# A change to a kernel

A Trainium2 kernel in raw Bass. Each change is traced through the code before it is run; then its result is given, and at the end why.

## The inputs

From the reference program:

~~~python
kernel_name = 'mk_sandwich_d1_jaxref_r8_3e604d'
~~~

The reference program's inputs, by name, type and shape:

~~~text
L0_attn_x: float32 [16, 512, 128]
L0_attn_Wr: float32 [128, 128]
L0_attn_Wk: float32 [128, 128]
L0_attn_Wv: float32 [128, 128]
L0_attn_Wo: float32 [128, 128]
L0_attn_r_mu: float32 [128]
L0_attn_k_mu: float32 [128]
L0_attn_v_mu: float32 [128]
L0_attn_w: float32 [128]
L0_attn_u: float32 [128]
L0_ffn_gate_W: float32 [8, 128]
L0_ffn_w1_e: float32 [8, 128, 512]
L0_ffn_w3_e: float32 [8, 128, 512]
L0_ffn_w2_e: float32 [8, 512, 128]
L0_ffn_w1_s: float32 [8, 128, 64]
L0_ffn_w3_s: float32 [8, 128, 64]
L0_ffn_w2_s: float32 [8, 64, 128]
~~~

## The kernel

This version passes the check below. Parts that the changes do not touch are left out, as marked.

~~~python
from contextlib import ExitStack
import concourse.bass as bass
from concourse import mybir
F32 = mybir.dt.float32
F32R = mybir.dt.float32r
BF16 = mybir.dt.bfloat16
I32 = mybir.dt.int32
ALU = mybir.AluOpType
ACT = mybir.ActivationFunctionType
AX_X = mybir.AxisListType.X
P = 128
EPS = 1e-5
LOWEST = -3.0e38
CONSTS = 23
def wait(eng, sem, value):
    if isinstance(value, int) and value <= 0:
        return
    eng.wait_ge(sem, value)
class Own:
    def __init__(self, eng, sem, per, step, passed=None):
        self.eng, self.sem, self.per, self.base, self.n, self.passed = eng, sem, per, step * per, 0, passed
    def did(self, ins):
        self.n += 1
        ins.then_inc(self.sem, 1)
    def settle(self):
        self.eng.wait_ge(self.sem, self.base + self.n)
        if self.passed is not None:
            self.eng.sem_inc(self.passed, 1)
    def end(self):
        assert self.n == self.per, (self.n, self.per)
def pipeline(eng, count, skew, step):
    first, last = skew + skew % 2 + 2, count - count % 2
    for t in range(first):
        step(t, t % 2, t // 2)
    with eng.Fori(0, (last - first) // 2) as i:
        for par in range(2):
            step(2 * i + (first + par), par, i + first // 2)
    for t in range(last, count + skew):
# ... lines 39 to 44 stand in the diff
    E, _, F = w1_d.shape
    NS, _, FS = w1s_d.shape
    J = T // P
    C = F // P
    SEL = 2
    TOK = NB * T
    assert D == P and NS * FS == F and NB % 2 == 0 and T == F == 512
    REGION = TOK + P
    SLOTS = SEL * TOK // P + E
    ROWS = E * REGION + E * P
    XW = D + 2
# ... lines 56 to 59 left out
    ys_d = nc.dram_tensor("ys_rows", [SEL * TOK, D], F32, kind="Internal").ap()
    ys_t = ys_d.rearrange("(b j p k) d -> b p j (k d)", p=P, j=J, k=SEL)
    xfT_d = nc.dram_tensor("xfT_batches", [NB * P, T], F32, kind="Internal").ap()
    with ExitStack() as ctx:
# ... lines 64 to 69 left out
        bank = [ctx.enter_context(nc.psum_tensor(f"bank{n}", [P, 512], F32)) for n in range(8)]
# ... lines 71 to 79 left out
        mix_w = sb("mix_w", [P, 3, 2, P])
        woT = sb("woT", [P, P])
        gateT = sb("gateT", [P, E])
# ... lines 83 to 88 left out
        grow = sb("grow", [P, T])
        ident = sb("ident", [P, P])
# ... lines 91 to 94 left out
        cnt = sb("cnt", [P, T])
# ... lines 96 to 98 left out
        xn = sb("xn", [P, J, D])
        xT = sb("xT", [P, 2, T + 2])
        ek = sb("ek", [P, 2, T])
        enk = sb("enk", [P, 2, T])
        th = sb("th", [P, 2, T])
        ekv = sb("ekv", [P, T])
        Aprev = sb("Aprev", [P, T])
        Bprev = sb("Bprev", [P, T])
        ekcnt = sb("ekcnt", [P, 2, T])
        vb = sb("vb", [P, T])
# ... lines 109 to 111 left out
        xf = sb("xf", [P, 2, J, XW])
        xfT = sb("xfT", [P, 2, T])
# ... lines 114 to 117 left out
        rstd, nbias = sb("rstd", [P, 2, 2 * J]), sb("nbias", [P, 2, 2 * J])
# ... lines 119 to 122 left out
        ldiff = sb("ldiff", [P, J, E])
        expl = sb("expl", [P, 2, J * E])
# ... lines 125 to 180 left out
        x_in, stage_in, xfT_out, scattered = sem2("x_in"), sem2("stage_in"), sem2("xfT_out"), sem2("scattered")
        hi_ready, lo_ready = sem("hi_ready"), sem("lo_ready")
        ln13_stats, ln13_rstd = sem("ln13_stats"), sem("ln13_rstd")
        ln2_stats, ln2_rstd = sem("ln2_stats"), sem("ln2_rstd")
        xn_ready, xT_psum, xT_ready = sem("xn_ready"), sem("xT_psum"), sem("xT_ready")
        rk_psum, v_psum, exps_ready = sem("rk_psum"), sem("v_psum"), sem("exps_ready")
        ekcnt_ready, y_ready, attn_psum, an_ready = sem("ekcnt_ready"), sem("y_ready"), sem("attn_psum"), sem("an_ready")
        xf_ready, xfT_psum, xfT_ready = sem("xf_ready"), sem("xfT_psum"), sem("xfT_ready")
        logits_psum, ldiff_ready, expl_ready = sem("logits_psum"), sem("ldiff_ready"), sem("expl_ready")
        both_ready, rank_psum, idx_ready = sem("both_ready"), sem("rank_psum"), sem("idx_ready")
# ... lines 191 to 201 left out
        own = {k: sem("own_" + k) for k in ("stats1", "stats3", "aggr", "mix", "ln2", "res", "route", "place", "table", "pool13", "pool2",
                                            "acc", "fln", "poolf")}
        act_passed, pool_passed, dve_passed = sem("act_passed"), sem("pool_passed"), sem("dve_passed")
        block = ctx.enter_context(nc.Block())
        ps_xT, ps_xfT, ps_r, ps_k, ps_attn, ps_small = (bank[n] for n in (0, 1, 2, 3, 6, 7))
        ps_v = (bank[4], bank[5])
        ps_logits = ps_small[:, 0:J * E]
# ... lines 209 to 212 left out
        def xcols(b):
            v = x_all[:, b, :] if isinstance(b, int) else x_all[:, bass.ds(b, 1), :].rearrange("p a n -> p (a n)")
            return v.rearrange("p (j d) -> p j d", d=D)
        @block.sync
        def _(sp):
            for n, wd in enumerate((Wr_d, Wk_d, Wv_d, Wo_d)):
                sp.dma_start(raw[:, n, :], wd).then_inc(w_small, 16)
            for b in range(2):
                sp.dma_start(xcols(b), x_t[b]).then_inc(x_in[b], 16)
            sp.dma_start(gate_raw[:, :], gate_d).then_inc(w_small, 16)
            for n, vd in enumerate((rmu_d, kmu_d, vmu_d)):
                sp.dma_start(mu[:, n:n + 1], vd.rearrange("(d a) -> d a", a=1)).then_inc(w_small, 16)
            sp.dma_start(wvec[:, :], w_d.rearrange("(d a) -> d a", a=1)).then_inc(w_small, 16)
            sp.dma_start(uvec[:, :], u_d.rearrange("(d a) -> d a", a=1)).then_inc(w_small, 16)
            for b in range(2, NB):
                sp.wait_ge(x_in[b % 2], 16 * (b // 2))
                sp.dma_start(xcols(b), x_t[b]).then_inc(x_in[b % 2], 16)
                if b == 5:
                    sp.dma_start(w2[:, :, :, :], w2_d.rearrange("e (c f) d -> f e c d", f=P)).then_inc(w_big, 16)
            def mix(t, par, half):
                if within(t, 2 * E):
                    wait(sp, lo_ready, t - 1)
                    src = (w3_d if par else w1_d)[half if isinstance(half, int) else bass.ds(half, 1)]
# ... lines 236 to 247 stand in the diff
                  .then_inc(stage_in[n], 16)
            sp.dma_start(w2s[:, :, :], w2s_d.rearrange("n f d -> (n f) d").rearrange("(c f) d -> f c d", f=P)).then_inc(w_big, 16)
            sp.wait_ge(table_ready, 1)
            for q in range(2):
                sp.wait_ge(scattered[q], NB // 2 * SEL * J * 16)
            sp.wait_ge(padded, (E + 1) * 16)
            def load_slot(k, par, half):
                wait(sp, xsT_psum, k - 1)
                wait(sp, row_known, k - 1)
                row = sp.value_load(slot_row[0:1, k:k + 1] if isinstance(k, int) else slot_row[0:1, bass.ds(k, 1)],
                                    min_val=0, max_val=ROWS - P)
                sp.dma_start(xs[:, par, :], xs_d[bass.ds(row, P), :]).then_inc(xs_in[par], 16)
            pipeline(sp, SLOTS, 0, load_slot)
            for q in range(2):
                sp.wait_ge(xfT_out[q], NB // 2 * 16)
            def carry(b, par, half):
                if within(b, NB):
                    wait(sp, fxT_ready, b - 1)
                    sp.dma_start(fxT[:, par, :], xfT_d[b * P:(b + 1) * P, :] if isinstance(b, int)
                                 else xfT_d[bass.ds(b * P, P), :]).then_inc(f_in[par], 16)
                    if isinstance(b, int) and b == 0:
                        for q in range(2):
                            sp.wait_ge(ys_out[q], SLOTS // 2 * 16)
                    wait(sp, shared_used, b - 1)
                    src = ys_t[b] if isinstance(b, int) else ys_t[bass.ds(b, 1)].rearrange("a p j d -> p (a j) d")
                    sp.dma_start(y2[:, par, :, :], src).then_inc(y2_in[par], 16)
                if within(b - 2, NB):
                    o = b - 2
                    sp.wait_ge(res_ready, b - 1)
                    dst = out_t[o] if isinstance(o, int) else out_t[bass.ds(o, 1)].rearrange("a p j d -> p (a j) d")
                    sp.dma_start(dst, res[:, par, :].rearrange("p (j d) -> p j d", d=D)).then_inc(out_done[par], 16)
            pipeline(sp, NB, 2, carry)
            for q in range(2):
                sp.wait_ge(out_done[q], NB // 2 * 16)
        @block.gpsimd
        def _(pool):
            g = nc.gpsimd
            g.memset(ident[:, :], 0.0).then_inc(consts0, 1)
# ... lines 286 to 300 left out
            numbers(cnt[:, 1:T], [[1, T - 1]])
# ... lines 302 to 306 left out
            for q in range(2):
                numbers(xf[:, q, :, D], [[2 * P, J]], base=2 * T * (q - 2), per_partition=2)
            pool.wait_ge(consts0, 2)
            const(g.affine_select(out=ident[:, :], in_=ident[:, :], compare_op=ALU.not_equal, fill=1.0, base=0,
# ... lines 311 to 313 left out
            assert n == CONSTS
            pool.wait_ge(consts, CONSTS)
            def rsqrt(me, stats_sem, count, ve, nm, rs, nb, done, width):
                pool.wait_ge(stats_sem, count)
                pool.sem_inc(pool_passed, 1)
                me.did(g.tensor_tensor(rs, ve, mhalf[:, 0:width], ALU.pow))
                me.settle()
# ... lines 321 to 350 stand in the diff
                                        zrow[:, :], None).then_inc(padded, 16)
            pool.dma_start(xs_d[E * REGION:ROWS, :].rearrange("(a p) d -> p a d", p=P),
                           zrow[:, :].rearrange("p (a d) -> p a d", a=1).to_broadcast([P, E, XW])).then_inc(padded, 16)
            def spread(k, par, half):
                pool.wait_ge(ys_ready, k + 1)
                pool.sem_inc(pool_passed, 1)
                pool.indirect_dma_start(ys_d[:, :], bass.IndirectOffsetOnAxis(ap=yrow[:, par:par + 1], axis=0),
                                        ys[:, par, :], None, bounds_check=SEL * TOK - 1, oob_is_err=False)\
                    .then_inc(ys_out[par], 16)
            pipeline(pool, SLOTS, 0, spread)
            def last_norm(b, par, half):
                if within(b, NB):
                    rsqrt(Own(pool, own["poolf"], 1, b, pool_passed), fstats, b + 1,
                          veps2[:, :], nmean2[:, :], rstd2[:, :], nbias2[:, :], frstd, J)
            pipeline(pool, NB, 0, last_norm)
        @block.scalar
        def _(act):
            s = nc.scalar
            act.wait_ge(w_small, 160)
            s.activation(eu[:, :], uvec[:, :], ACT.Exp).then_inc(setup_act, 1)
            act.wait_ge(setup_dve, 2)
            s.activation(decay[:, :], wfull[:, :], ACT.Exp, scale=-1.0).then_inc(setup_act, 1)
            s.activation(grow[:, :], wfull[:, :], ACT.Exp).then_inc(setup_act, 1)
            act.wait_ge(consts, CONSTS)
            def norm(dst, src, rs, nb):
                for j in range(J):
# ... lines 377 to 435 stand in the diff
            act.wait_ge(y_ready, NB)
            act.wait_ge(v_psum, NB)
            def tile(k, par, half):
                if within(k - 1, SLOTS):
                    act.wait_ge(g_psum, k)
                    wait(act, h_ready, k - 1)
                    s.activation(sg, ps_g[:, :], ACT.Silu).then_inc(silu_ready, 1)
                if within(k, SLOTS):
                    act.wait_ge(xsT_psum, k + 1)
                    wait(act, u_psum, k - 1)
                    s.activation(xsTh[:, par, :], ps_xsT[:, 0:P], ACT.Copy).then_inc(xsTh_ready, 1)
                if within(k - 2, SLOTS):
                    act.wait_ge(hT_psum, k - 1)
                    wait(act, y_psum, k - 3)
                    s.activation(hT[:, par, :], ps_hT[:, :], ACT.Copy).then_inc(hT_ready, 1)
                if within(k - 3, SLOTS):
# ... lines 452 to 454 left out
                    if not isinstance(k, int):
# ... lines 456 to 458 left out
                    s.activation(ys[:, q, :], ps_y[:, 0:D], ACT.Copy).then_inc(ys_ready, 1)
# ... lines 460 to 462 left out
            def shared(t, par, half):
                def silu(c):
                    act.wait_ge(fgu_psum, C * t + (c + 1))
                    wait(act, fh_ready, C * t + (c - 1))
                    s.activation(fsg[:, c % 2, :], ps_fg[c % 2][:, :], ACT.Silu).then_inc(fsilu, 1)
                if within(t, NB):
                    act.wait_ge(f_in[par], 16 * half + 16)
                    wait(act, fgu_psum, C * (t - 1))
                    s.activation(fxTh[:, par, :], fxT[:, par, :], ACT.Copy).then_inc(fxTh_ready, 1)
                    for c in range(C):
                        silu(c)
                if within(t - 1, NB):
                    act.wait_ge(frstd, t)
                    wait(act, res_ready, t - 1)
                    norm(lambda j: fn[:, j, :], acc2, rstd2, nbias2).then_inc(fn_ready, 1)
            pipeline(act, NB, 1, shared)
        @block.tensor
        def _(pe):
            p = nc.tensor
            pe.wait_ge(w_small, 160)
            pe.wait_ge(consts, CONSTS)
            for n in range(4):
                p.transpose(bank[0][:, n * P:(n + 1) * P], raw[:, n, :], ident[:, :])
# ... lines 486 to 537 stand in the diff
                p.matmul(dst, lh, rl, start=False, stop=False)
                return p.matmul(dst, lh, rh, start=False, stop=True)
            pe.wait_ge(w_big, 32)
            pe.wait_ge(lo_ready, 2 * E)
            pe.wait_ge(table_ready, 1)
            def expert(k):
                return pe.value_load(slot_ei[0:1, k:k + 1] if isinstance(k, int) else slot_ei[0:1, bass.ds(k, 1)],
# ... lines 545 to 547 left out
            def tile(k, par, half):
                def up(dst, e, n):
                    at = bass.ds(e * (2 * F) + n * F, F)
                    return split(dst[:, :], (xsTh[:, 1 - par, :], xsTl[:, 1 - par, :]), (w13hf[:, at], w13lf[:, at]))
                if within(k - 1, SLOTS):
                    e = expert(k - 1)
                    pe.wait_ge(xsT_ready, k)
                    wait(pe, silu_ready, k - 1)
                    up(ps_g, e, 0).then_inc(g_psum, 1)
                if within(k, SLOTS):
                    pe.wait_ge(xs_in[par], 16 * half + 16)
                    wait(pe, xsT_ready, k)
                    p.transpose(ps_xsT[:, 0:P], xs[:, par, 0:D], ident[:, :]).then_inc(xsT_psum, 1)
                if within(k - 2, SLOTS):
                    pe.wait_ge(h_ready, k - 1)
                    wait(pe, hT_ready, k - 2)
                    for c in range(C):
                        last = p.transpose(ps_hT[:, c * P:(c + 1) * P], h[:, par, c * P:(c + 1) * P], ident[:, :])
                    last.then_inc(hT_psum, 1)
                if within(k - 1, SLOTS):
                    up(ps_u, e, 1).then_inc(u_psum, 1)
                if within(k - 3, SLOTS):
                    e3 = expert(k - 3)
                    pe.wait_ge(hT_ready, k - 2)
                    wait(pe, ys_ready, k - 3)
                    for c in range(C):
                        last = p.matmul(ps_y[:, 0:D], hT[:, 1 - par, c * P:(c + 1) * P],
                                        w2f[:, bass.ds(e3 * F + c * D, D)], start=(c == 0), stop=(c == C - 1))
                    last.then_inc(y_psum, 1)
# ... lines 577 to 579 left out
            def shared(t, par, half):
                def up(c):
                    wait(pe, fh_ready, C * t + (c - 1))
                    x = (fxTh[:, par, :], fxTl[:, par, :])
                    for n, dst in enumerate((ps_fg, ps_fu)):
                        last = split(dst[c % 2][:, :], (sh_h[:, n, c * P:(c + 1) * P], sh_l[:, n, c * P:(c + 1) * P]), x)
                    last.then_inc(fgu_psum, 1)
                def down(b, q, c):
                    pe.wait_ge(fh_ready, C * b + (c + 1))
                    if c == 0:
                        wait(pe, shared_used, b - 1)
                    for j in range(J):
                        last = p.matmul(ps_sh[q][:, j * P:(j + 1) * P], fh[:, c % 2, j * P:(j + 1) * P], w2s[:, c, :],
                                        start=(c == 0 and j == 0), stop=(c == C - 1), skip_group_check=True)
                    last.then_inc(down_done, 1)
# ... lines 595 to 603 left out
            pipeline(pe, NB, 1, shared)
        @block.vector
        def _(dve):
# ... lines 607 to 611 left out
            v.tensor_scalar(wfull[:, :], wfull[:, :], wvec[:, 0:1], None, ALU.add).then_inc(setup_dve, 1)
            v.tensor_scalar(omu[:, :], mu[:, :], -1.0, 1.0, ALU.mult, ALU.add).then_inc(setup_dve, 1)
            dve.wait_ge(setup_dve, 3)
            dve.wait_ge(turned, 1)
            for n in range(3):
                src = bank[0][:, n * P:(n + 1) * P]
                v.tensor_scalar(mix_w[:, n, 0, :], src, mu[:, n:n + 1], None, ALU.mult).then_inc(setup_dve, 1)
                v.tensor_scalar(mix_w[:, n, 1, :], src, omu[:, n:n + 1], None, ALU.mult).then_inc(setup_dve, 1)
            v.tensor_scalar(woT[:, :], bank[0][:, 3 * P:4 * P], 0.5, None, ALU.mult).then_inc(setup_dve, 1)
            v.tensor_copy(gateT[:, :], bank[1][:, 0:E]).then_inc(setup_dve, 1)
            dve.wait_ge(setup_act, 3)
# ... lines 623 to 629 stand in the diff
                aggr = Own(dve, own["aggr"], 1, t)
                mix = Own(dve, own["mix"], 6, b)
                ln2 = Own(dve, own["ln2"], J + 1, b)
                rsd = Own(dve, own["res"], 1, b)
                route = Own(dve, own["route"], 10, c)
                place = Own(dve, own["place"], 10, c)
                one, two = (chosen[:, k, :].rearrange("p (j e) -> p j e", e=E) for k in range(SEL))
                logits = ps_logits.rearrange("p (j e) -> p j e", e=E)
                best = xf[:, cp, :, D + 1]
                def low():
                    dve.wait_ge(hi_ready, t + 1)
                    if isinstance(half, int):
                        hi, lo = w13h[:, half, par, :], w13l[:, half, par, :]
                    else:
# ... lines 644 to 654 stand in the diff
                    mix.did(v.tensor_tensor(vb[:, :], ekv[:, :], Bprev[:, :], ALU.mult))
                def m_aprev():
                    mix.did(v.tensor_tensor_scan(Aprev[:, 2:T], decay[:, 1:T - 1], ekv[:, 1:T - 1], 0.0,
# ... lines 658 to 665 stand in the diff
                                                   op0=ALU.mult, op1=ALU.add))
# ... lines 667 to 678 stand in the diff
                    ln2.settle()
                    dve.sem_inc(dve_passed, 1)
                    for j in range(J):
                        last = v.bn_aggr(mv2[:, j, :], st2[:, j, :])
                    ln2.did(last)
# ... lines 684 to 709 stand in the diff
                    route.did(v.tensor_tensor(one, cand[:, :, :], over(best), ALU.is_equal))
                def r_rest():
                    route.settle()
                    route.did(v.scalar_tensor_tensor(out=rest[:, :, :], in0=one, scalar=LOWEST, in1=ldiff[:, :, :],
                                                     op0=ALU.mult, op1=ALU.add))
                def r_rmax():
                    route.settle()
                    route.did(v.tensor_reduce(rmax[:, :], rest[:, :, :], AX_X, ALU.max))
                def r_cand2():
                    route.settle()
                    route.did(v.tensor_tensor(cand2[:, :, :], rest[:, :, :], over(rmax[:, :]), ALU.is_equal))
                def r_cand3():
                    route.settle()
                    route.did(v.tensor_tensor(cand3[:, :, :], cand2[:, :, :], first[:, :, :], ALU.mult))
                def r_best2():
                    route.settle()
                    route.did(v.tensor_reduce(cbest2[:, :], cand3[:, :, :], AX_X, ALU.max))
                def r_two():
                    route.settle()
                    route.did(v.tensor_tensor(two, cand3[:, :, :], over(cbest2[:, :]), ALU.is_equal))
                def r_both():
                    route.settle()
                    route.end()
                    v.tensor_tensor(both[:, :], chosen[:, 0, :], chosen[:, 1, :], ALU.add).then_inc(both_ready, 1)
# ... lines 734 to 740 stand in the diff
                    place.did(v.tensor_scalar(xf[:, cp, :, D], xf[:, cp, :, D], float(2 * 2 * T), None, ALU.add))
                    place.settle()
# ... lines 743 to 749 stand in the diff
                def p_gates2():
                    place.settle()
                    place.did(v.tensor_tensor(nextrow[:, :], ps_total, nextrow[:, :], ALU.add))
                    eight = slice(c * 8, c * 8 + 8) if isinstance(c, int) else bass.ds(c * 8, 8)
                    place.did(v.scalar_tensor_tensor(
                        out=gates_all[:, eight].rearrange("p (k j) -> p k j", k=SEL), in0=gsum[:, :, :], scalar=0.5,
                        in1=zinv[:, :].rearrange("p (a j) -> p a j", a=1).to_broadcast([P, SEL, J]),
                        op0=ALU.mult, op1=ALU.mult))
                def p_pick():
                    place.did(v.tensor_tensor(picked[:, :, :].rearrange("p (k j) e -> p k (j e)", k=SEL), chosen[:, :, :],
                                              twice(rank[:, :, :].rearrange("p j e -> p (j e)")), ALU.mult))
                def p_rows():
                    place.settle()
                    place.did(v.tensor_reduce(posf[:, :], picked[:, :, :], AX_X, ALU.add))
                    place.settle()
# ... lines 765 to 771 stand in the diff
                        rsd.settle()
                        rsd.end()
                        dve.sem_inc(dve_passed, 1)
                    stats3.did(v.bn_stats(st[:, J + j, :], xcols(b)[:, j, :]))
                def run(has, *parts):
                    if has:
                        for part in parts:
                            part() if callable(part) else part[0](*part[1:])
                run(has_b, m_ekv, m_bprev, m_vb, m_aprev, m_cnt, m_wkv, m_y)
                if within(t, 2 * E):
                    low()
                if has_a:
                    dve.wait_ge(x_in[par], 16 * half + 16)
# ... lines 785 to 808 stand in the diff
                    if has_b:
# ... lines 810 to 816 stand in the diff
                            last = v.bn_aggr(mv[:, par, j, :], st[:, j, :])
                    aggr.did(last)
# ... lines 819 to 825 stand in the diff
                dc.settle()
            for n in range(2):
                dve.wait_ge(hi_ready, 2 * E + n + 1)
                v.tensor_tensor(sh_l[:, n, :], stage[:, n, :], sh_h[:, n, :].bitcast(F32), ALU.subtract).then_inc(lo_ready, 1)
            dve.wait_ge(w_big, 32)
            do(v.tensor_scalar(w2s[:, :, :], w2s[:, :, :], 0.5 / NS, None, ALU.mult))
            dve.wait_ge(own["place"], NB * 10)
            do(v.tensor_scalar(padrow[:, :], nextrow[:, :], lane[:, 0:1], None, ALU.add))
# ... lines 834 to 838 left out
            do(v.tensor_reduce(tnum[:, :], tedge[:, :, :], AX_X, ALU.add))
            dc.did(v.tensor_tensor_scan(tend[:, :], one8[:, :], tnum[:, :], 0.0, ALU.mult, ALU.add))
            do(v.tensor_scalar(tjump[:, :], tnum[:, :], -float(P), float(REGION), ALU.mult, ALU.add))
# ... lines 842 to 844 left out
            dc.did(v.tensor_reduce(slot_n[:, :], past[:, :, :].rearrange("p e n -> p n e"), AX_X, ALU.add))
# ... lines 846 to 852 left out
            v.scalar_tensor_tensor(out=slot_row[:, :], in0=slotno[:, :], scalar=float(P), in1=slot_r[:, :],
                                   op0=ALU.mult, op1=ALU.add).then_inc(table_ready, 1)
            def tile(k, par, half):
# ... lines 856 to 859 left out
                if within(k - 1, SLOTS):
                    dve.wait_ge(silu_ready, k)
                    dve.wait_ge(u_psum, k)
                    wait(dve, hT_psum, k - 2)
                    v.tensor_tensor(h[:, 1 - par, :], ps_u[:, :], sg, ALU.mult).then_inc(h_ready, 1)
# ... lines 865 to 871 left out
                if within(k, SLOTS):
                    dve.wait_ge(xs_in[par], 16 * half + 16)
                    wait(dve, yrow_ready, k - 1)
                    ne = slot_ne[:, k:k + 1] if isinstance(k, int) else slot_ne[:, bass.ds(k, 1)]
                    v.scalar_tensor_tensor(out=row[:, par:par + 1], in0=xs[:, par, D + 1:D + 2], scalar=ne,
                                           in1=xs[:, par, D:D + 1], op0=ALU.not_equal, op1=ALU.add).then_inc(row_known, 1)
            pipeline(dve, SLOTS, 3, tile)
            dve.wait_ge(ys_ready, SLOTS)
            def combine(t, par, half):
                b, q = t - 1, 1 - par
                acc_own = Own(dve, own["acc"], 3 * J + 1, b)
                has, has_b = within(t, NB), within(b, NB)
# ... lines 884 to 886 left out
                def hidden(c):
                    dve.wait_ge(fsilu, C * t + (c + 1))
                    wait(dve, down_done, C * t + (c - 1))
                    v.tensor_tensor(fh[:, c % 2, :], ps_fu[c % 2][:, :], fsg[:, c % 2, :], ALU.mult).then_inc(fh_ready, 1)
# ... lines 891 to 895 left out
                if has_b:
                    dve.wait_ge(down_done, C * t)
                    dve.wait_ge(y2_in[q], 8 * (b - (1 - par)) + 16 if not isinstance(b, int) else 16 * (b // 2) + 16)
                    wait(dve, fn_ready, t - 1)
# ... lines 900 to 911 left out
                if has_b:
                    acc_own.settle()
                    dve.sem_inc(dve_passed, 1)
# ... lines 915 to 918 left out
                if has_b:
                    acc_own.settle()
                    dve.sem_inc(dve_passed, 1)
                    for j in range(J):
                        last = v.bn_aggr(mv2[:, j, :], st2[:, j, :])
# ... lines 924 to 926 left out
                    v.tensor_scalar(veps2[:, :], mv2[:, :, 1], EPS, None, ALU.add).then_inc(shared_used, 1)
                    v.tensor_scalar(nmean2[:, :], mv2[:, :, 0], -1.0, None, ALU.mult).then_inc(fstats, 1)
# ... lines 929 to 957 left out
~~~

## The check

Each version is built for the chip and then run in the instruction-level simulator with its race detector on. The run must end, and the outputs must be finite and agree with the reference within bounds. A version can fail by a data race, a semaphore race, a deadlock, NaN or inf, wrong values, a read of memory that it has not written, or a refusal by the build. The simulator fills memory that was never written with NaN and refuses most reads of bytes that still belong to an earlier tile. The race detector takes semaphore waits and drains, with what follows from them, as order. Queue order serves between TensorE's matmuls and transposes, except in the row-tile case below; on another engine it does not order a compute instruction's write after an earlier compute instruction's read, whatever the distance. It also counts as data races, when nothing orders them, two engines on one PSUM bank and 32-partition quadrant, reads included; two matmuls from different row tiles of one tiling mode into one bank and quadrant; and two Pool instructions in which different Q7 cores both read or both write the same 16 partitions, the cores being counted from each operand's start partition. A wait on an engine's compute instruction covers its earlier compute instructions. Most reads of SBUF or PSUM bytes last written under another tensor's name are refused, padding included.

## Change 1, to the kernel above

~~~diff
--- before.py
+++ after.py
@@ -39,6 +39,11 @@
         step(t, t % 2, t // 2)
 def within(t, count):
     return not isinstance(t, int) or 0 <= t < count
+def wait_turns(eng, sems, amount, n, par):
+    if isinstance(n, int):
+        wait(eng, sems[par], amount * (n // 2))
+    else:
+        eng.wait_ge(sems[par], amount // 2 * (n - par))
 def build(nc, x_d, Wr_d, Wk_d, Wv_d, Wo_d, rmu_d, kmu_d, vmu_d, w_d, u_d,
           gate_d, w1_d, w3_d, w2_d, w1s_d, w3s_d, w2s_d, out_d):
     NB, T, D = x_d.shape
@@ -236,12 +241,12 @@
                     if not isinstance(half, int):
                         src = src.rearrange("a d f -> d (a f)")
                     sp.dma_start(stage[:, par, :], src).then_inc(stage_in[par], 16)
-                if within(t - 3, NB):
-                    b, q = t - 3, 1 - par
-                    sp.wait_ge(xfT_ready, t - 2)
-                    sp.dma_start(xfT_d[b * P:(b + 1) * P, :] if isinstance(b, int) else xfT_d[bass.ds(b * P, P), :],
-                                 xfT[:, q, :]).then_inc(xfT_out[q], 16)
-            pipeline(sp, NB, 3, mix)
+                c = t - 4
+                if within(c, NB):
+                    sp.wait_ge(xfT_ready, c + 1)
+                    sp.dma_start(xfT_d[c * P:(c + 1) * P, :] if isinstance(c, int) else xfT_d[bass.ds(c * P, P), :],
+                                 xfT[:, par, :]).then_inc(xfT_out[par], 16)
+            pipeline(sp, NB, 4, mix)
             sp.wait_ge(lo_ready, 2 * E)
             for n, wd in enumerate((w1s_d, w3s_d)):
                 sp.dma_start(stage[:, n, :].rearrange("p (n f) -> p n f", f=FS), wd.rearrange("n d f -> d n f"))\
@@ -321,30 +326,32 @@
                 g.tensor_tensor(nb, nm, rs, ALU.mult).then_inc(done, 1)
                 me.end()
             def step(t, par, half):
-                def scatter(k, b, q):
-                    for j in range(J):
+                m, b, c, d = t - 2, t - 3, t - 4, t - 5
+                def scatter(k, js, q):
+                    for j in js:
                         pool.indirect_dma_start(
                             xs_d[:, :], bass.IndirectOffsetOnAxis(ap=idx[:, q, k * J + j:k * J + j + 1], axis=0),
                             xf[:, q, j, :], None).then_inc(scattered[q], 16)
-                if within(t - 2, NB):
-                    rsqrt(Own(pool, own["pool2"], 1, t - 2, pool_passed), ln2_stats, t - 1,
+                if within(b, NB):
+                    rsqrt(Own(pool, own["pool2"], 1, b, pool_passed), ln2_stats, b + 1,
                           veps2[:, :], nmean2[:, :], rstd2[:, :], nbias2[:, :], ln2_rstd, J)
-                if within(t - 4, NB):
-                    scatter(1, t - 4, par)
-                if within(t, NB + 2):
+                if within(m, NB):
+                    pool.wait_ge(exps_ready, m + 1)
+                    pool.sem_inc(pool_passed, 1)
+                    wait(pool, y_ready, m - 1)
+                    pool.sem_inc(pool_passed, 1)
+                    g.tensor_tensor(ekcnt[:, par, :], ek[:, par, :], cnt[:, :], ALU.mult).then_inc(ekcnt_ready, 1)
+                if within(d, NB):
+                    scatter(1, range(1, J), 1 - par)
+                if within(t, NB + 3):
                     rsqrt(Own(pool, own["pool13"], 1, t, pool_passed), ln13_stats, t + 1,
                           veps[:, par, :], nmean[:, par, :], rstd[:, par, :], nbias[:, par, :], ln13_rstd, 2 * J)
-                if within(t - 1, NB):
-                    pool.wait_ge(exps_ready, t)
+                if within(c, NB):
+                    pool.wait_ge(idx_ready, c + 1)
                     pool.sem_inc(pool_passed, 1)
-                    wait(pool, y_ready, t - 2)
-                    pool.sem_inc(pool_passed, 1)
-                    g.tensor_tensor(ekcnt[:, 1 - par, :], ek[:, 1 - par, :], cnt[:, :], ALU.mult).then_inc(ekcnt_ready, 1)
-                if within(t - 3, NB):
-                    pool.wait_ge(idx_ready, t - 2)
-                    pool.sem_inc(pool_passed, 1)
-                    scatter(0, t - 3, 1 - par)
-            pipeline(pool, NB, 4, step)
+                    scatter(0, range(J), par)
+                    scatter(1, range(1), par)
+            pipeline(pool, NB, 5, step)
             pool.wait_ge(pads_ready, 1)
             for e in range(E):
                 pool.indirect_dma_start(xs_d[:, :], bass.IndirectOffsetOnAxis(ap=padidx[:, e:e + 1], axis=0),
@@ -377,59 +384,48 @@
                     last = s.activation(dst(j), src[:, j, :], ACT.Identity, bias=nb[:, j:j + 1], scale=rs[:, j:j + 1])
                 return last
             def step(t, par, half):
+                m, b, c = t - 2, t - 3, t - 4
+                if within(m, NB):
+                    act.wait_ge(ln13_rstd, m + 1)
+                    wait(act, xT_psum, m)
+                    act.sem_inc(act_passed, 1)
+                    norm(lambda j: xn[:, j, :], xcols(m), rstd[:, par, 0:J], nbias[:, par, 0:J]).then_inc(xn_ready, 1)
                 if within(t, 2 * E):
                     act.wait_ge(stage_in[par], 16 * half + 16)
                     act.sem_inc(act_passed, 1)
                     s.activation(w13h[:, half, par, :] if isinstance(half, int)
                                  else w13h[:, bass.ds(half, 1), par, :].rearrange("p a f -> p (a f)"),
                                  stage[:, par, :], ACT.Copy).then_inc(hi_ready, 1)
-                if within(t - 3, NB):
-                    b, q = t - 3, 1 - par
+                if within(m, NB):
+                    act.wait_ge(xT_psum, m + 1)
+                    wait(act, v_psum, m - 1)
+                    s.activation(xT[:, par, 2:T + 2], ps_xT[:, :], ACT.Copy).then_inc(xT_ready, 1)
+                if within(c, NB):
                     act.wait_ge(ln13_rstd, t)
-                    if not isinstance(t, int):
-                        act.wait_ge(scattered[q], SEL * J * 8 * (t - 3 - (1 - par)))
-                    elif b >= 2:
-                        act.wait_ge(scattered[q], SEL * J * 16 * (b // 2))
+                    wait_turns(act, scattered, SEL * J * 16, c, par)
                     act.sem_inc(act_passed, 1)
-                    norm(lambda j: xf[:, q, j, 0:D], xcols(b), rstd[:, q, J:2 * J], nbias[:, q, J:2 * J])\
+                    norm(lambda j: xf[:, par, j, 0:D], xcols(c), rstd[:, 1 - par, J:2 * J], nbias[:, 1 - par, J:2 * J])\
                         .then_inc(xf_ready, 1)
-                if within(t - 1, NB):
-                    q = 1 - par
-                    act.wait_ge(ln13_rstd, t)
-                    wait(act, xT_psum, t - 1)
-                    act.sem_inc(act_passed, 1)
-                    norm(lambda j: xn[:, j, :], xcols(t - 1), rstd[:, q, 0:J], nbias[:, q, 0:J]).then_inc(xn_ready, 1)
-                if within(t - 3, NB):
-                    q = 1 - par
-                    act.wait_ge(xfT_psum, t - 2)
-                    wait(act, logits_psum, t - 4)
-                    if not isinstance(t, int):
-                        act.wait_ge(xfT_out[q], 8 * (t - 3 - (1 - par)))
-                    elif t - 3 >= 2:
-                        act.wait_ge(xfT_out[q], 16 * ((t - 3) // 2))
-                    s.activation(xfT[:, q, :], ps_xfT[:, :], ACT.Copy).then_inc(xfT_ready, 1)
-                if within(t - 1, NB):
-                    q = 1 - par
-                    act.wait_ge(xT_psum, t)
-                    wait(act, v_psum, t - 2)
-                    s.activation(xT[:, q, 2:T + 2], ps_xT[:, :], ACT.Copy).then_inc(xT_ready, 1)
-                if within(t - 3, NB):
-                    act.wait_ge(ldiff_ready, t - 2)
-                    s.activation(expl[:, 1 - par, :], ldiff[:, :, :].rearrange("p j e -> p (j e)"), ACT.Exp)\
+                    act.wait_ge(xfT_psum, c + 1)
+                    wait(act, logits_psum, c - 1)
+                    wait_turns(act, xfT_out, 16, c, par)
+                    s.activation(xfT[:, par, :], ps_xfT[:, :], ACT.Copy).then_inc(xfT_ready, 1)
+                if within(m, NB):
+                    act.wait_ge(rk_psum, m + 1)
+                    wait(act, y_ready, m - 1)
+                    wait(act, ekcnt_ready, m - 1)
+                    s.activation(th[:, par, :], ps_r[:, :], ACT.Tanh, scale=0.5)
+                    s.activation(enk[:, par, :], ps_k[:, :], ACT.Exp, scale=-1.0)
+                    s.activation(ek[:, par, :], ps_k[:, :], ACT.Exp).then_inc(exps_ready, 1)
+                if within(c, NB):
+                    act.wait_ge(ldiff_ready, c + 1)
+                    s.activation(expl[:, par, :], ldiff[:, :, :].rearrange("p j e -> p (j e)"), ACT.Exp)\
                      .then_inc(expl_ready, 1)
-                if within(t - 2, NB):
-                    act.wait_ge(ln2_rstd, t - 1)
+                if within(b, NB):
+                    act.wait_ge(ln2_rstd, b + 1)
                     norm(lambda j: an[:, j, :], ps_attn[:, :].rearrange("p (j d) -> p j d", d=D), rstd2, nbias2)\
                         .then_inc(an_ready, 1)
-                if within(t - 1, NB):
-                    q = 1 - par
-                    act.wait_ge(rk_psum, t)
-                    wait(act, y_ready, t - 2)
-                    wait(act, ekcnt_ready, t - 2)
-                    s.activation(th[:, q, :], ps_r[:, :], ACT.Tanh, scale=0.5)
-                    s.activation(enk[:, q, :], ps_k[:, :], ACT.Exp, scale=-1.0)
-                    s.activation(ek[:, q, :], ps_k[:, :], ACT.Exp).then_inc(exps_ready, 1)
-            pipeline(act, NB, 3, step)
+            pipeline(act, NB, 4, step)
             for n in range(2):
                 act.wait_ge(stage_in[n], 16 * E + 16)
                 s.activation(sh_h[:, n, :], stage[:, n, :], ACT.Copy).then_inc(hi_ready, 1)
@@ -486,52 +482,52 @@
             p.transpose(bank[1][:, 0:E], gate_raw[:, :], ident[0:E, 0:E]).then_inc(turned, 1)
             pe.wait_ge(setup_dve, 11)
             def step(t, par, half):
-                if within(t - 3, NB):
-                    pe.wait_ge(xf_ready, t - 2)
-                    wait(pe, xfT_ready, t - 3)
-                    for j in range(J):
-                        last = p.transpose(ps_xfT[:, j * P:(j + 1) * P], xf[:, 1 - par, j, 0:D], ident[:, :])
+                m, b, c = t - 2, t - 3, t - 4
+                def project(n, dst):
+                    p.matmul(dst[:, :], mix_w[:, n, 0, :], xT[:, par, 2:T + 2], start=True, stop=False)
+                    return p.matmul(dst[:, :], mix_w[:, n, 1, :], xT[:, par, 1:T + 1], start=False, stop=True)
+                if within(m, NB):
+                    pe.wait_ge(xn_ready, m + 1)
+                    wait(pe, xT_ready, m)
+                    for j in range(J):
+                        last = p.transpose(ps_xT[:, j * P:(j + 1) * P], xn[:, j, :], ident[:, :])
+                    last.then_inc(xT_psum, 1)
+                    pe.wait_ge(xT_ready, m + 1)
+                    wait(pe, exps_ready, m)
+                    project(0, ps_r)
+                    project(1, ps_k).then_inc(rk_psum, 1)
+                if within(c, NB):
+                    pe.wait_ge(xf_ready, c + 1)
+                    wait(pe, xfT_ready, c)
+                    for j in range(J):
+                        last = p.transpose(ps_xfT[:, j * P:(j + 1) * P], xf[:, par, j, 0:D], ident[:, :])
                     last.then_inc(xfT_psum, 1)
-                if within(t - 2, NB):
-                    pe.wait_ge(y_ready, t - 1)
-                    wait(pe, an_ready, t - 2)
-                    for j in range(J):
-                        last = p.matmul(ps_attn[:, j * P:(j + 1) * P], y[:, par, j * P:(j + 1) * P], woT[:, :],
+                if within(b, NB):
+                    pe.wait_ge(y_ready, b + 1)
+                    wait(pe, an_ready, b)
+                    for j in range(J):
+                        last = p.matmul(ps_attn[:, j * P:(j + 1) * P], y[:, 1 - par, j * P:(j + 1) * P], woT[:, :],
                                         start=True, stop=True)
                     last.then_inc(attn_psum, 1)
-                if within(t - 1, NB):
-                    pe.wait_ge(xn_ready, t)
-                    wait(pe, xT_ready, t - 1)
-                    for j in range(J):
-                        last = p.transpose(ps_xT[:, j * P:(j + 1) * P], xn[:, j, :], ident[:, :])
-                    last.then_inc(xT_psum, 1)
-                if within(t - 3, NB):
-                    pe.wait_ge(xfT_ready, t - 2)
-                    wait(pe, idx_ready, t - 3)
-                    for j in range(J):
-                        last = p.matmul(ps_logits[:, j * E:(j + 1) * E], xfT[:, 1 - par, j * P:(j + 1) * P], gateT[:, :],
+                if within(c, NB):
+                    pe.wait_ge(xfT_ready, c + 1)
+                    wait(pe, idx_ready, c)
+                    for j in range(J):
+                        last = p.matmul(ps_logits[:, j * E:(j + 1) * E], xfT[:, par, j * P:(j + 1) * P], gateT[:, :],
                                         start=True, stop=True)
                     last.then_inc(logits_psum, 1)
-                def project(n, dst):
-                    p.matmul(dst[:, :], mix_w[:, n, 0, :], xT[:, 1 - par, 2:T + 2], start=True, stop=False)
-                    return p.matmul(dst[:, :], mix_w[:, n, 1, :], xT[:, 1 - par, 1:T + 1], start=False, stop=True)
-                if within(t - 1, NB):
-                    pe.wait_ge(xT_ready, t)
-                    wait(pe, exps_ready, t - 1)
-                    project(0, ps_r)
-                    project(1, ps_k).then_inc(rk_psum, 1)
-                if within(t - 1, NB):
-                    wait(pe, y_ready, t - 2)
-                    project(2, ps_v[1 - par]).then_inc(v_psum, 1)
-                if within(t - 3, NB):
-                    pe.wait_ge(both_ready, t - 2)
+                if within(m, NB):
+                    wait(pe, y_ready, m - 1)
+                    project(2, ps_v[par]).then_inc(v_psum, 1)
+                if within(c, NB):
+                    pe.wait_ge(both_ready, c + 1)
                     p.matmul(ps_rank, upper[:, :], both[:, :], start=True, stop=False)
                     for j in range(1, J):
                         p.matmul(ps_rank[:, j * E:J * E], ones[:, :], both[:, 0:(J - j) * E], start=False, stop=(j == J - 1))
                     for j in range(J):
                         last = p.matmul(ps_total, ones[:, :], both[:, j * E:(j + 1) * E], start=(j == 0), stop=(j == J - 1))
                     last.then_inc(rank_psum, 1)
-            pipeline(pe, NB, 3, step)
+            pipeline(pe, NB, 4, step)
             def split(dst, left, right, last_stop=True):
                 (lh, ll), (rh, rl) = left, right
                 p.matmul(dst, ll, rh, start=True, stop=False)
@@ -623,7 +619,7 @@
             def over(small):
                 return small.rearrange("p (j a) -> p j a", a=1).to_broadcast([P, J, E])
             def step(t, par, half):
-                b, c, cp = t - 2, t - 3, 1 - par
+                b, c, bp, cp = t - 3, t - 4, 1 - par, par
                 has_a, has_b, has_c = within(t, NB), within(b, NB), within(c, NB)
                 stats1 = Own(dve, own["stats1"], J, t)
                 stats3 = Own(dve, own["stats3"], J, b)
@@ -644,11 +640,11 @@
                         hi, lo = (w[:, bass.ds(half, 1), par, :].rearrange("p a f -> p (a f)") for w in (w13h, w13l))
                     v.tensor_tensor(lo, stage[:, par, :], hi.bitcast(F32), ALU.subtract).then_inc(lo_ready, 1)
                 def m_ekv():
-                    dve.wait_ge(v_psum, t - 1)
-                    dve.wait_ge(exps_ready, t - 1)
-                    mix.did(v.tensor_tensor(ekv[:, :], ps_v[par][:, :], ek[:, par, :], ALU.mult))
+                    dve.wait_ge(v_psum, b + 1)
+                    dve.wait_ge(exps_ready, b + 1)
+                    mix.did(v.tensor_tensor(ekv[:, :], ps_v[bp][:, :], ek[:, bp, :], ALU.mult))
                 def m_bprev():
-                    mix.did(v.tensor_tensor_scan(Bprev[:, 2:T], grow[:, 1:T - 1], enk[:, par, 1:T - 1], 0.0,
+                    mix.did(v.tensor_tensor_scan(Bprev[:, 2:T], grow[:, 1:T - 1], enk[:, bp, 1:T - 1], 0.0,
                                                  ALU.mult, ALU.add))
                 def m_vb():
                     mix.settle()
@@ -658,8 +654,8 @@
                                                  ALU.mult, ALU.add))
                 def m_cnt():
                     mix.settle()
-                    dve.wait_ge(ekcnt_ready, t - 1)
-                    mix.did(v.tensor_tensor(vb[:, :], vb[:, :], ekcnt[:, par, :], ALU.add))
+                    dve.wait_ge(ekcnt_ready, b + 1)
+                    mix.did(v.tensor_tensor(vb[:, :], vb[:, :], ekcnt[:, bp, :], ALU.add))
                 def m_wkv():
                     mix.settle()
                     mix.did(v.scalar_tensor_tensor(out=vb[:, :], in0=vb[:, :], scalar=eu[:, 0:1], in1=Aprev[:, :],
@@ -667,12 +663,12 @@
                 def m_y():
                     mix.settle()
                     mix.end()
-                    wait(dve, attn_psum, t - 3)
-                    v.scalar_tensor_tensor(out=y[:, par, :], in0=th[:, par, :], scalar=1.0, in1=vb[:, :],
+                    wait(dve, attn_psum, b - 1)
+                    v.scalar_tensor_tensor(out=y[:, bp, :], in0=th[:, bp, :], scalar=1.0, in1=vb[:, :],
                                            op0=ALU.add, op1=ALU.mult).then_inc(y_ready, 1)
                 def l_stats(j):
                     if j == 0:
-                        dve.wait_ge(attn_psum, t - 1)
+                        dve.wait_ge(attn_psum, b + 1)
                         dve.sem_inc(dve_passed, 1)
                     ln2.did(v.bn_stats(st2[:, j, :], ps_attn[:, j * P:(j + 1) * P]))
                 def l_aggr():
@@ -684,26 +680,23 @@
                 def l_done():
                     ln2.settle()
                     ln2.end()
-                    wait(dve, an_ready, t - 2)
+                    wait(dve, an_ready, b)
                     v.tensor_scalar(veps2[:, :], mv2[:, :, 1], EPS, None, ALU.add)
                     v.tensor_scalar(nmean2[:, :], mv2[:, :, 0], -1.0, None, ALU.mult).then_inc(ln2_stats, 1)
                 def r_max():
-                    dve.wait_ge(logits_psum, t - 2)
+                    dve.wait_ge(logits_psum, c + 1)
                     route.did(v.tensor_reduce(lmax[:, :], logits, AX_X, ALU.max))
                 def r_diff():
                     route.settle()
-                    wait(dve, expl_ready, t - 3)
+                    wait(dve, expl_ready, c)
                     v.tensor_tensor(ldiff[:, :, :], logits, over(lmax[:, :]), ALU.subtract).then_inc(ldiff_ready, 1)
                 def r_cand():
-                    dve.wait_ge(ldiff_ready, t - 2)
+                    dve.wait_ge(ldiff_ready, c + 1)
                     route.did(v.scalar_tensor_tensor(out=cand[:, :, :], in0=ldiff[:, :, :], scalar=0.0,
                                                      in1=first[:, :, :], op0=ALU.is_equal, op1=ALU.mult))
                 def r_best():
                     route.settle()
-                    if not isinstance(c, int):
-                        dve.wait_ge(scattered[cp], SEL * J * 8 * (c - (1 - par)))
-                    elif c >= 2:
-                        dve.wait_ge(scattered[cp], SEL * J * 16 * (c // 2))
+                    wait_turns(dve, scattered, SEL * J * 16, c, cp)
                     route.did(v.tensor_reduce(best, cand[:, :, :], AX_X, ALU.max))
                 def r_one():
                     route.settle()
@@ -734,7 +727,7 @@
                 def twice(x):
                     return x.rearrange("p (a n) -> p a n", a=1).to_broadcast([P, SEL, J * E])
                 def p_gates():
-                    dve.wait_ge(expl_ready, t - 2)
+                    dve.wait_ge(expl_ready, c + 1)
                     place.did(v.tensor_tensor(pickedg[:, :, :].rearrange("p (k j) e -> p k (j e)", k=SEL), chosen[:, :, :],
                                               twice(expl[:, cp, :]), ALU.mult))
                     place.did(v.tensor_reduce(zsum[:, :], expl[:, cp, :].rearrange("p (j e) -> p j e", e=E), AX_X, ALU.add))
@@ -743,7 +736,7 @@
                     place.did(v.tensor_reduce(gsum[:, :, :].rearrange("p k j -> p (k j)"), pickedg[:, :, :], AX_X, ALU.add))
                     place.did(v.reciprocal(zinv[:, :], zsum[:, :]))
                 def p_rank():
-                    dve.wait_ge(rank_psum, t - 2)
+                    dve.wait_ge(rank_psum, c + 1)
                     place.did(v.tensor_tensor(rank[:, :, :], ps_rank.rearrange("p (j e) -> p j e", e=E),
                                               nextrow[:, :].rearrange("p (a e) -> p a e", a=1).to_broadcast([P, J, E]),
                                               ALU.add))
@@ -765,7 +758,7 @@
                     place.end()
                     v.tensor_copy(idx[:, cp, :], posf[:, :]).then_inc(idx_ready, 1)
                 def residual():
-                    dve.wait_ge(an_ready, t - 1)
+                    dve.wait_ge(an_ready, b + 1)
                     rsd.did(v.tensor_tensor(xcols(b), an[:, :, :], xcols(b), ALU.add))
                 def stats_of_b(j):
                     if j == 0:
@@ -785,24 +778,15 @@
                     dve.sem_inc(dve_passed, 1)
                     for j in range(J):
                         stats1.did(v.bn_stats(st[:, j, :], xcols(t)[:, j, :]))
-                run(has_b, (l_stats, 0), (l_stats, 1))
-                run(has_c, r_max)
-                run(has_b, (l_stats, 2))
-                run(has_c, r_diff)
-                run(has_b, (l_stats, 3))
-                run(has_c, r_cand)
+                for j in range(J):
+                    run(has_b, (l_stats, j))
                 run(has_b, l_aggr)
-                run(has_c, r_best, r_one)
+                run(has_c, r_max, r_diff)
                 run(has_b, l_done)
-                run(has_c, r_rest, r_rmax, r_cand2, r_cand3, r_best2, r_two, r_both, p_gates)
+                run(has_c, r_cand, r_best, r_one, r_rest, r_rmax, r_cand2, r_cand3, r_best2, r_two, r_both, p_gates)
                 run(has_b, residual)
-                run(has_c, p_rank)
-                run(has_b, (stats_of_b, 0), (stats_of_b, 1))
-                run(has_c, p_gates2)
-                run(has_b, (stats_of_b, 2))
-                run(has_c, p_pick)
-                run(has_b, (stats_of_b, 3))
-                run(has_c, p_rows)
+                for j in range(J):
+                    run(has_b, (stats_of_b, j))
                 if has_a or has_b:
                     if has_a:
                         stats1.settle()
@@ -810,7 +794,7 @@
                         stats3.settle()
                     dve.sem_inc(dve_passed, 1)
                     wait(dve, xn_ready, t - 1)
-                    wait(dve, xf_ready, t - 3)
+                    wait(dve, xf_ready, t - 4)
                     dve.sem_inc(dve_passed, 1)
                     for j in range(2 * J):
                         if (j < J and has_a) or (j >= J and has_b):
@@ -819,7 +803,8 @@
                     aggr.settle()
                     v.tensor_scalar(veps[:, par, :], mv[:, par, :, 1], EPS, None, ALU.add)
                     v.tensor_scalar(nmean[:, par, :], mv[:, par, :, 0], -1.0, None, ALU.mult).then_inc(ln13_stats, 1)
-            pipeline(dve, NB, 3, step)
+                run(has_c, p_rank, p_gates2, p_pick, p_rows)
+            pipeline(dve, NB, 4, step)
             dc = Own(dve, own["table"], 13, 0)
             def do(ins):
                 dc.did(ins)
~~~

### Trace

1. The hunks, in order.
- `wait_turns` is a new helper: `amount * (n // 2)` for an int, else `amount // 2 * (n - par)`.
- sync: the xfT store moves to c = t-4, buffer `par`, skew 4; it touches xfT, xfT_d and xfT_out.
- gpsimd: m, b, c, d = t-2, t-3, t-4, t-5. ekcnt moves ahead of rsqrt13, rsqrt13 runs for `within(t, NB + 3)`, the scatters split over two steps, skew 5. It touches idx, xf, scattered, rstd, veps.
- scalar: the same stages with skew 4. It touches xn, xT, xf, xfT, th/enk/ek, expl, an.
- tensor: the same; banks 0, 1, 2, 3, 4/5, 6, 7.
- vector: b = t-3, c = t-4, bp = 1-par, cp = par. Waits are reworded in b and c, parts are reordered, `xf_ready` is waited to t-4, the rank part moves to the end, skew 4.

2. `wait_turns`. For c = 6, par 0, `scattered` gives 128·3 = 384; in loop form, 64·(6-0) = 384. For c = 7, par 1: 128·3, against 64·6. They are equal. Each batch adds SEL·J·16 = 128 to its parity's semaphore. Scatters of batch c need `idx_ready` c+1, which comes after the wait in batch c, so no later DMA can fill the count early. For `xfT_out` the store of c follows `xfT_ready` c+1, which follows the ScalarE wait. This closes.

3. Is rstd overwritten too early? Pool step t writes `rstd[:, par, :]`. Its earlier contents, from step t-2, serve the norm of m = t-2 at scalar step t and the norm of c = t-5 at scalar step t-1 (`rstd[:, 1 - par, ...]`). VectorE publishes ln13_stats t+1 only after `wait(dve, xn_ready, t - 1)`, which covers m = t-2, and `wait(dve, xf_ready, t - 4)`, which covers c = t-5. Both readers are covered. The same waits protect veps and nmean, because xn_ready t-1 follows `ln13_rstd` t-1. The body of the loop closes.

4. Two-deep buffers. ek, th and enk of m overwrite those of m-2, whose last reader is `m_y`; `wait(act, y_ready, m - 1)` counts y through m-2. For ekcnt, `wait(pool, y_ready, m - 1)` says the same. xT of m-2 is last read by `project(2, ...)`, and `wait(act, v_psum, m - 1)` covers it. y of b-2 is covered by `wait(dve, attn_psum, b - 1)`. ps_v of m-2 is covered by `wait(pe, y_ready, m - 1)`. All these close.

5. PSUM banks. Bank 6: the next attention write waits `an_ready` b, and the ScalarE read comes after `ln2_rstd`, hence after the VectorE stats. Bank 7: logits of c wait `idx_ready` c, so the postponed `p_rank` and `p_gates2` of c-1 have finished. The rank matmuls wait `both_ready` c+1, after VectorE's logits reads. Banks 0 and 1 wait xT_ready m and xfT_ready c. No pair is left unordered here.

6. Do the engines form a cycle in a middle step, t = 8? The VectorE order is: mixing of b = 5 needs v_psum 6 and exps_ready 6, both from step 7; ekcnt_ready 6 comes from pool step 7. Then `low` needs hi_ready 9, from scalar step 8 after the norm of m = 6, which needs ln13_rstd 7, from step 6. TensorE step 8 transposes m = 6, projects, takes c = 4 (xf_ready 5, from scalar step 8 after ln13_rstd 8, step 7), then attention of b = 5 once y_ready is 6. VectorE then has attn_psum 6. Pool step 8 takes ln2_stats 6, exps_ready 7 and then ln13_stats 9. VectorE's xn_ready 7 is scalar m = 6, and xf_ready 4 is c = 3. No cycle appears.

7. Split scatter: at pool step t the first five scatters of c go out from `par`; at step t+1, d equals that c and `1 - par` is the same buffer. Three remain: 4+1+3 = 8 = SEL·J. The last is at t = NB+4, inside skew 5. This closes.

8. First trips: `veps` is formed from all 2J columns of mv, although the second half has no bn_aggr before t = 3. Steps 0 and 1 also read those columns before any printed aggregation; the initialising lines are left out. Step 2 reads the same buffer as step 0, so it adds no new unwritten bytes.

9. Drain trips. NB is even by the assertion, and `pipeline(dve, NB, 4, step)` runs t = NB through NB+3 as ints after the loop. has_a is false there. has_b, with b = t-3, holds for t = NB, NB+1 and NB+2. The block `if has_a or has_b` is entered at all three, and the unchanged line `wait(dve, xn_ready, t - 1)` asks:
- t = NB: NB-1;
- t = NB+1: NB;
- t = NB+2: NB+1.

10. Can xn_ready reach NB+1? Its printed increment is `norm(lambda j: xn[:, j, :], ...).then_inc(xn_ready, 1)`, on the last activation of the norm, once per `within(m, NB)`. With m = t-2 this is t = 2 through NB+1, so NB increments in all. `norm` returns only the last instruction, so the four activations give one increment, not four. The TensorE use `pe.wait_ge(xn_ready, m + 1)` agrees with one per batch. `wait` skips only values at or below zero and clamps nothing at the top. Before the change b = t-2 ended at t = NB+1, and the largest demand was NB, which was met. The longer skew adds a step whose demand exceeds the supply by one.

11. Does that step matter? At t = NB+2 VectorE must aggregate statistics of b = NB-1 and increment ln13_stats to NB+3. It stops at the wait. Pool's rsqrt13 at t = NB+2 waits for ln13_stats NB+3; ScalarE at t = NB+3 waits `ln13_rstd` NB+3 for c = NB-1; TensorE waits xf_ready NB. None can release VectorE. The neighbouring wait, xf_ready t-4 = NB-2, is satisfiable.

12. Ranking: the accesses traced above are ordered, and no earlier wrong value was found. The excess wait is certain on every schedule, because the count is fixed by the loop bounds. The forecast is a hang in the drain of the first pipeline, with VectorE waiting for xn_ready NB+1 while only NB are ever produced.

Verdict before the run: it deadlocks (chance of passing: 3 in 100).

### Result

The version deadlocked.

~~~text
DeadlockException: Deadlock detected!
simulate(): machine quiescent with 5 timeline(s) still parked — deadlock:
  The program has branches, so an instruction said to be still to come may never run.
  Core 0: DVE is stuck at I-4118 (EventSemaphore, just before kernel.py:801): xn_ready (Sem121) is 16 and must be >= 17. Everything found on this core that adds to it has run; ACT I-1303 (Activation, kernel.py:384) is the last in program order.
  Core 0: PL is stuck at I-777 (EventSemaphore, just before kernel.py:324): ln13_stats (Sem117) is 18 and must be >= 19. DVE I-4125 (TensorScalarPtr, kernel.py:805) would add 1, but comes 6 instructions after I-4118, where DVE is stuck.
  Core 0: SP is stuck at I-159 (DMACopy, kernel.py:247): xfT_ready (Sem133) is 15 and must be >= 16. ACT I-1359 (Activation, kernel.py:412) would add 1, but comes 6 instructions after I-1351, where ACT is stuck.
  Core 0: PE is stuck at I-2000 (EventSemaphore, just before kernel.py:503): xf_ready (Sem131) is 15 and must be >= 16. ACT I-1355 (Activation, kernel.py:384) would add 1, but comes 4 instructions after I-1351, where ACT is stuck.
  Core 0: ACT is stuck at I-1351 (EventSemaphore, just before kernel.py:384): ln13_rstd (Sem118) is 18 and must be >= 19. PL I-781 (TensorTensor, kernel.py:326) would add 1, but comes 3 instructions after I-777, where PL is stuck.
~~~

## Trying a fix

Steps 9 to 11 of the trace found this fault. In the DVE line, `xn_ready` is 16, NB, and 17 is asked at t = 18 by `wait(dve, xn_ready, t - 1)`; the stalls of PL, SP, PE and ACT follow. The target must stop at NB.

~~~diff
--- before.py
+++ after.py
@@ -794,5 +794,5 @@
                         stats3.settle()
                     dve.sem_inc(dve_passed, 1)
-                    wait(dve, xn_ready, t - 1)
+                    wait(dve, xn_ready, min(t - 1, NB) if isinstance(t, int) else t - 1)
                     wait(dve, xf_ready, t - 4)
                     dve.sem_inc(dve_passed, 1)
~~~

At t = NB+2 the wait asks for NB, which is reached; earlier steps keep their targets. No batch NB needs its `rstd`. Reuse of `veps`, `nmean` and `mv` stays ordered, because `xf_ready` NB-2 follows `ln13_rstd` NB+1, which covers step NB. The other drain counts match their producers when recounted. The risk is a race or a wrong value in the last trips or later phases, which the stop hid. Chance of passing: 88 in 100.

The patched version passed the check.

The run confirms that the clamp ends the deadlock and that the drain behind it completes in the simulator; the patched version was not run on a chip. The patch cures the fault: it drops one count that nothing produces, adds no order, and gives up no overlap and no part of the change. The printed lines show no other drain wait that asks for more than its producer makes.

## Why change 1 failed

A wait for at least a count can end only if the program makes that many increments. Here both numbers are fixed by loop bounds, so no schedule helps. Before the change `b = t - 2` ended at t = NB + 1, where the same unchanged line asked for exactly NB.

A chip would hang too: the Trainium skill's page "Debugging Trainium Hangs" lists unsatisfiable semaphore waits as a cause of hangs (not run).

The trace in hindsight. Steps 9 and 10 decided it, and both hold: the last drain trip that enters the block asks for one increment more than is made. Step 11's chain matches three of the four other parked engines. It did not name the fourth, sync, which is parked on the xfT store behind ScalarE. Step 8 leaned on initialising lines that are left out and concluded only that step 2 adds no new unwritten bytes. The patched version differs only in the clamp, so its pass agrees with the closings of steps 2 to 8 in the simulator.

To carry over. When a software pipeline gains a stage, recount each wait target written in t, at the last drain trip that reaches the wait, against the total increments its producer makes, including waits on lines the change leaves untouched.
